# A change to a kernel

A Trainium2 kernel in raw Bass for eight cores. Each change is traced through the code before it is run; then its result is given, and at the end why.

## The inputs

From the reference program:

~~~python
kernel_name = 'mk_flamingo_gated_d4_seqx_r8_6dfb48'
~~~

The reference program's inputs, by name, type and shape, before any split over the cores:

~~~text
x: float32 [4, 512, 128]
ctx_1024: float32 [4, 77, 128]
mask_Bx1xSxS2_if1: int32 [4, 1, 512, 77]
mask_BxS2_bk0: bool [4, 77]
g_xattn: float32 [4]
g_ffn: float32 [4]
L0_xattn_qkv_w: float32 [384, 128]
L0_xattn_qkv_b: float32 [384]
L0_xattn_sa_out_w: float32 [128, 128]
L0_xattn_sa_out_b: float32 [128]
L0_xattn_in_proj_w: float32 [384, 128]
L0_xattn_in_proj_b: float32 [384]
L0_xattn_mha_out_w: float32 [128, 128]
L0_xattn_mha_out_b: float32 [128]
L0_xattn_lin1_w: float32 [512, 128]
L0_xattn_lin1_b: float32 [512]
L0_xattn_lin2_w: float32 [128, 512]
L0_xattn_lin2_b: float32 [128]
L0_xattn_ln1_g: float32 [128]
L0_xattn_ln1_b: float32 [128]
L0_xattn_ln2_g: float32 [128]
L0_xattn_ln2_b: float32 [128]
L0_xattn_ln3_g: float32 [128]
L0_xattn_ln3_b: float32 [128]
L0_ffn_gate_w: float32 [16, 128]
L0_ffn_gate_b: float32 [16]
L0_ffn_We1: float32 [16, 128, 64]
L0_ffn_be1: float32 [16, 64]
L0_ffn_We2: float32 [16, 64, 128]
L0_ffn_be2: float32 [16, 128]
L0_ffn_We3: float32 [16, 128, 64]
L0_ffn_be3: float32 [16, 64]
L0_ffn_ws1: float32 [128, 128]
L0_ffn_bs1: float32 [128]
L0_ffn_ws2: float32 [128, 128]
L0_ffn_bs2: float32 [128]
L0_ffn_ws3: float32 [128, 128]
L0_ffn_bs3: float32 [128]
L1_xattn_Wv: float32 [8, 8]
L1_xattn_Wk: float32 [8, 8]
L1_xattn_Wq: float32 [8, 8]
L1_xattn_Wo: float32 [128, 128]
L1_xattn_bo: float32 [128]
L1_ffn_gate_w: float32 [8, 128]
L1_ffn_gate_b: float32 [8]
L1_ffn_W1: float32 [8, 128, 512]
L1_ffn_b1: float32 [8, 512]
L1_ffn_W2: float32 [8, 512, 128]
L1_ffn_b2: float32 [8, 128]
L2_xattn_ln_x_w: float32 [128]
L2_xattn_ln_x_b: float32 [128]
L2_xattn_ln_l_w: float32 [128]
L2_xattn_ln_l_b: float32 [128]
L2_xattn_Wq: float32 [128, 512]
L2_xattn_Wkv: float32 [128, 1024]
L2_xattn_q_scale: float32 [64]
L2_xattn_k_scale: float32 [64]
L2_xattn_Wo: float32 [512, 128]
L2_xattn_ln_o_w: float32 [128]
L2_xattn_ln_o_b: float32 [128]
L2_ffn_gate_w: float32 [8, 128]
L2_ffn_expert_bias: float32 [8]
L2_ffn_w1: float32 [8, 128, 352]
L2_ffn_w2: float32 [8, 352, 128]
L2_ffn_w3: float32 [8, 128, 352]
L3_xattn_Wq1: float32 [128, 128]
L3_xattn_Wk1: float32 [128, 128]
L3_xattn_Wv1: float32 [128, 128]
L3_xattn_Wq2: float32 [128, 128]
L3_xattn_Wk2: float32 [128, 128]
L3_xattn_Wv2: float32 [128, 128]
L3_xattn_fc1_w: float32 [128, 128]
L3_xattn_fc1_b: float32 [128]
L3_xattn_fc2_w: float32 [128, 128]
L3_xattn_fc2_b: float32 [128]
L3_xattn_ln1_g: float32 [128]
L3_xattn_ln1_b: float32 [128]
L3_xattn_ln2_g: float32 [128]
L3_xattn_ln2_b: float32 [128]
L3_xattn_ln3_g: float32 [128]
L3_xattn_ln3_b: float32 [128]
L3_ffn_W_fc: float32 [512, 128]
L3_ffn_b_fc: float32 [512]
L3_ffn_A_fc: float32 [16, 128]
L3_ffn_B_fc: float32 [512, 16]
L3_ffn_W_proj: float32 [128, 512]
L3_ffn_b_proj: float32 [128]
L3_ffn_A_proj: float32 [16, 512]
L3_ffn_B_proj: float32 [128, 16]
~~~

## The kernel

This version passes the check below. Parts that the changes do not touch are left out, as marked.

~~~python
from contextlib import ExitStack
import concourse.bass as bass
from concourse import mybir
F32 = mybir.dt.float32
I32 = mybir.dt.int32
U8 = mybir.dt.uint8
U16 = mybir.dt.uint16
BF16 = mybir.dt.bfloat16
ALU = mybir.AluOpType
ACT = mybir.ActivationFunctionType
AX = mybir.AxisListType
P = 128
B, T, S2 = 4, 512, 77
# ... lines 14 to 16 left out
J = 2
OWN, OTHER = 0, 1
# ... lines 19 to 23 left out
BLOCKS = (["l0_v", "l0_sa", "l0_q", "l0_k", "l0_mv", "l0_mo"] + [f"l0_up{c}" for c in range(4)]
          + [f"l0_down{c}" for c in range(4)] + ["l0_s1", "l0_s3", "l0_s2"]
          + ["l1_q", "l1_k", "l1_v", "l1_o"]
# ... lines 27 to 39 left out
PAIR_NORMS = ["l0_in", "l0_1", "l0_2", "l0_3", "l0_moe", "l1_in", "l1_moe"]
OWN_NORMS = ["l2_lat", "l2_out", "l2_moe", "l3_in", "l3_1"]
# ... lines 42 to 73 left out
def flamingo_kernel(nc, x, ctx_t, ctx_k, attn_mask, key_mask, earlier, half, gates, blocks, cols, rows, consts, picks, own_values,
                    gate16, be2, l1_gate, l2_gate, We1, We2, We3, W1, W2, w1, w2, w3, A_fc, B_fc, A_proj, B_proj, out):
    with ExitStack() as ctx:
# ... lines 77 to 86 left out
        def bank(j, k):
            return psum[:, 4 * j + k, :]
# ... lines 89 to 113 left out
        def blk(name):
            return blocks_sb[:, BLOCKS.index(name), :]
# ... lines 116 to 128 left out
        XT = [sb(f"XT{j}", [P, T]) for j in range(J)]
        FA = [sb(f"FA{j}", [P, T]) for j in range(J)]
        FB = [sb(f"FB{j}", [P, T]) for j in range(J)]
        FC = [sb(f"FC{j}", [P, T]) for j in range(J)]
# ... lines 133 to 139 left out
        arena = sb("arena", [P, 15104])
        used = [0]
        def take(n, rows_=P):
            a = arena[0:rows_, used[0]:used[0] + n]
            used[0] += n
            assert used[0] <= 15104, used[0]
            return a
# ... lines 147 to 164 left out
        ROUNDS = [(0, 1), (B - 1, B - 2)]
        logits_kept = {}
        OTHERS_STAGES = ["l0_attn", "l0_moe", "l1_attn", "l1_gate"]
        OWN_STAGES = ["l0_attn", "l0_moe", "l1_attn", "l1_moe", "l2_attn", "l2_moe", "l3_attn", "l3_ffn"]
        STAGES = [OTHERS_STAGES, OWN_STAGES]
        def setup_pe(pe):
            pe.wait_ge(loaded, 16 * len(FIRST_LOADS))
            nc.tensor.matmul(psum[:, 0, 0:P], blk("l0_v"), blk("l0_sa"), start=True, stop=True)
            nc.tensor.matmul(psum[:, 0, P:P + 1], blk("l0_sa"), col("l0_bv"), start=True, stop=True)
            nc.tensor.matmul(psum[:, 1, 0:P], blk("l1_k"), blk("l1_q"), start=True, stop=True).then_inc(fold_prod, 1)
# ... lines 175 to 180 left out
        def setup_dve(dve):
# ... lines 182 to 184 left out
            nc.vector.tensor_copy(blk("l0_v"), psum[:, 0, 0:P])
            nc.vector.tensor_tensor(col("l0_bo"), psum[:, 0, P:P + 1], col("l0_bo"), ALU.add)
            nc.vector.tensor_copy(blk("l1_q"), psum[:, 1, 0:P]).then_inc(folded, 1)
# ... lines 188 to 200 left out
        def stages_of(r):
            LAST = r == len(ROUNDS) - 1
# ... lines 203 to 217 left out
            def in_attention(name, j):
                return LAST and name == "l1_moe" and j == OWN
            def norm_bank(name, j, k):
                if LAST and name == "l1_moe":
                    return psum[:, 6 if j == OWN else 2 + k, :]
                return bank(j, k) if name in PAIR_NORMS else own_bank(j, k)
# ... lines 224 to 232 left out
            def pe_keep_warm(dst, n):
                for _ in range(n):
                    nc.tensor.matmul(dst, picks_sb[:, 0:P].bitcast(BF16), picks_sb[:, 0:T].bitcast(BF16),
                                     start=True, stop=True)
            def pe_norm_in(pe, name, j, src, warm=None):
                for t in range(norm_tiles(name)):
                    last = nc.tensor.transpose(norm_bank(name, j, 3)[:, t * P:(t + 1) * P], src[:, t * P:(t + 1) * P], ident)
                last.then_inc(norm_in, 1)
                if j == lanes_of(name)[-1]:
                    if warm is None:
                        warm = PAIR_WARM if name in PAIR_NORMS else OWN_WARM if name in OWN_NORMS else HALF_WARM
                    pe_keep_warm(bank(j, 2) if name in PAIR_NORMS else psum[:, 2, :], warm)
            def pe_norm_out(pe, name, j):
                if in_attention(name, j):
                    pe.wait_ge(norm_xn, norm_tile(name, j, NT - 1))
                for t in range(norm_tiles(name)):
                    pe.wait_ge(norm_xn, norm_tile(name, j, t))
                    last = nc.tensor.transpose(norm_bank(name, j, 2)[:, t * P:(t + 1) * P], XN[j][:, t, :], ident)
                last.then_inc(norm_out, 1)
            def dve_norm_stats(dve, ch, name, j):
                n = norm_tiles(name)
                dve.wait_ge(norm_in, norm(name, j))
                for t in range(n):
                    ch.tag(nc.vector.bn_stats(stats[j][:, t, :], norm_bank(name, j, 3)[:, t * P:(t + 1) * P]))
                ch.settle()
                for t in range(n):
                    ch.tag(nc.vector.bn_aggr(mv[j][:, t, :], stats[j][:, t, :]))
                ch.settle()
                if name == "l2_lat":
                    ins = nc.vector.tensor_scalar(var[j][:, 0:n], mv[j][:, 0:n, 1], 1.0 + EPS, EPS * EPS,
                                                  ALU.mult, ALU.add)
                else:
                    ins = nc.vector.tensor_scalar(var[j][:, 0:n], mv[j][:, 0:n, 1], EPS, None, ALU.add)
                ins.then_inc(norm_var, 1)
            def dve_norm_scale(dve, name, j):
                dve.wait_ge(norm_rstd, norm(name, j))
                for t in range(norm_tiles(name)):
                    nc.vector.tensor_scalar(XN[j][:, t, :], norm_bank(name, j, 3)[:, t * P:(t + 1) * P],
                                            mv[j][:, t, 0:1], rstd[j][:, t:t + 1],
                                            ALU.subtract, ALU.mult).then_inc(norm_xn, 1)
            def dve_norm(dve, ch, name):
                for j in lanes_of(name):
                    dve_norm_stats(dve, ch, name, j)
                for j in lanes_of(name):
                    dve_norm_scale(dve, name, j)
            def pool_norm(pool, name, lanes=None):
                n = norm_tiles(name)
                for j in lanes or lanes_of(name):
                    pool.wait_ge(norm_var, norm(name, j))
                    nc.gpsimd.tensor_tensor(rstd[j][:, 0:n], var[j][:, 0:n], minus_half[:, 0:n], ALU.pow)\
                        .then_inc(norm_rstd, 1)
            def act_norm(act, name, buf, g=None, b=None, lanes=None):
                for j in lanes or lanes_of(name):
                    act.wait_ge(norm_out, norm(name, j))
                    dst = buf[j][:, :] if name in PAIR_NORMS else buf[OWN][:, tokens(j)]
                    src = norm_bank(name, j, 2)
                    if g is None:
                        ins = nc.scalar.activation(dst, src, ACT.Identity)
                    else:
                        ins = nc.scalar.activation(dst, src, ACT.Identity, bias=col(b), scale=col(g))
                    ins.then_inc(norm_T, 1)
# ... lines 294 to 316 left out
            UNITS_OF = {"l0": 2, "l1": 4}
            HEAD_DIM = {"l0": 16, "l1": 8}
            att_units = {"l0": [(j, t, 0) for j in range(J) for t in range(NT)],
                         "l1": [(j, 2 * tp + s, h) for j in range(J) for tp in range(NT // 2) for h in range(2)
                                for s in range(2)]}
            att_base = {"l0": 0, "l1": len(att_units["l0"])}
# ... lines 323 to 326 left out
            k_feat = [take(S2) for _ in range(J)]
# ... lines 328 to 337 left out
            mask_in = [FC[j][:, 0:NT * S2].bitcast(I32) for j in range(J)]
# ... lines 339 to 341 left out
            def pe_keys_values(j, keys, values):
                nc.tensor.matmul(bank(j, 0)[:, 0:S2], keys, ctxT[j][:, :], start=True, stop=True)
                for c in range(CHUNKS):
                    last = nc.tensor.matmul(flat_values(j)[:, c * P:(c + 1) * P], ctx_flat[j][:, c * P:(c + 1) * P],
                                            values, start=True, stop=True)
                return last
            def dve_own_values(j, layer):
                own = own_values_sb[:, ("l0", "l1").index(layer), :].bitcast(BF16)
                return nc.vector.tensor_tensor(v_flat[j].rearrange("p c f -> p (c f)"), flat_values(j), own, ALU.mult)
# ... lines 351 to 361 left out
            def att_done(layer, n):
                return att_base[layer] - (layer == "l1") + n + 1
            def tile_ends(layer):
                if layer == "l0":
                    return {n: n % NT for n in range(J * NT)}
# ... lines 367 to 373 stand in the diff
                    u = base + n
                    if layer == "l0" and n == len(units) // J:
                        pe.wait_ge(l0_act, l0_a("q", 1))
                    if n >= 2:
                        pe.wait_ge(att_centred, u - 1)
                    for q in range(2):
                        h = half * HU + 4 * q
                        dst = psum[:, 2 * (u % 2) + q, 0:4 * S2]
                        if layer == "l1":
# ... lines 383 to 385 left out
                        last = nc.tensor.matmul(dst, Q[j][:, t * P:(t + 1) * P], k_heads[j][:, h * S2:(h + 4) * S2],
# ... lines 387 to 389 left out
                def turn(n):
                    u = base + n
                    if n == last_unit:
                        pe.wait_ge(att_last_normed, 2 * r + 1 + (layer == "l1"))
# ... lines 394 to 402 left out
                def outputs_of(n):
                    j, t = units[n][0], ends[n]
                    b = n // ub
                    if n >= last_unit - 1:
                        pe.wait_ge(att_last_moved, 2 * r + 1 + (layer == "l1"))
                    if n == last_unit:
                        pe.wait_ge(att_moved, att_done(layer, n - 1))
                    elif n == last_unit - 1:
# ... lines 411 to 414 left out
                    for i in range(max(len(chunks) for _, chunks in parts_of)):
                        for g, (half, chunks) in enumerate(parts_of):
                            if i < len(chunks):
                                rows_ = slice(g * GROUP, (g + 1) * GROUP)
                                w = weights_t[(b * ub // 2 + half) % 4]
                                last = nc.tensor.matmul(psum[rows_, 6 + j, t * P:(t + 1) * P],
                                                        v_flat[j][:, chunks[i], rows_], w[:, chunks[i], t % 2 * P:(t % 2 + 1) * P],
# ... lines 422 to 429 stand in the diff
                for n in range(len(units)):
                    if n + RING < len(units):
                        scores(n + RING)
                    turn(n)
                    if n - 1 in ends:
                        outputs_of(n - 1)
                    if n in meanwhile:
                        meanwhile[n]()
# ... lines 438 to 443 left out
            def att_act(act, layer, scale, second_norm=None, meanwhile={}):
                units, base = att_units[layer], att_base[layer]
                def exps(n):
                    u = base + n
                    act.wait_ge(att_centred, u + 1)
                    w = weights[u % RING][:, 0:FLAT]
                    nc.scalar.activation(w, w, ACT.Exp, scale=scale).then_inc(att_exps, 1)
                exps(0)
                if second_norm:
                    second_norm()
                for n in range(1, RING - 1):
                    exps(n)
                for n in range(len(units)):
                    u, g, s = base + n, n // 2, n % 2
                    if n + RING - 1 < len(units):
                        exps(n + RING - 1)
                    if n == len(units) - 2:
                        continue
                    act.wait_ge(att_turned, u + 1)
                    if g >= 4:
                        act.wait_ge(att_pv, tile_outputs(layer, n - 8))
                    nc.scalar.activation(turned_home(n), turned_chunks(layer, n).rearrange("p (c q) -> p c q", q=P), ACT.Copy)\
# ... lines 466 to 472 stand in the diff
                    u = base + n
                    w, m = weights[u % RING][:, 0:FLAT], row_max[u % RING]
                    s = score_banks(u)
                    dve.wait_ge(att_scores, u + 1)
                    if n >= RING:
                        dve.wait_ge(att_turned, u - RING + 1)
                    ch.link(nc.vector.tensor_reduce(m.rearrange("p (b h) -> p b h", b=2), s, AX.X, ALU.max))
# ... lines 480 to 487 stand in the diff
                    u = base + n
                    if n + 2 < len(units):
                        centre(n + 2)
                    dve.wait_ge(att_exps, u + 1)
                    ch.link(nc.vector.tensor_reduce(row_sum[u % RING], by_head(weights[u % RING][:, 0:FLAT]), AX.X, ALU.add))
                    if n >= RING:
                        dve.wait_ge(att_normed, att_done(layer, n - RING))
                    nc.vector.reciprocal(row_inv[u % RING], row_sum[u % RING]).then_inc(att_inv, 1)
                    if n in meanwhile:
                        meanwhile[n]()
                n = len(units) - 1
                w = by_head(weights[(base + n) % RING][:, 0:FLAT])
                ch.settle()
                dve.wait_ge(att_inv, base + n + 1)
                nc.vector.tensor_tensor(w, w, row_inv[(base + n) % RING].unsqueeze(2).to_broadcast([P, HU, S2]), ALU.mult)\
                    .then_inc(att_last_normed, 1)
                dve.wait_ge(att_turned, base + n)
                if n - 1 >= 8:
                    dve.wait_ge(att_pv, tile_outputs(layer, n - 1 - 8))
                nc.vector.tensor_copy(turned_home(n - 1), turned_chunks(layer, n - 1).rearrange("p (c q) -> p c q", q=P))\
                    .then_inc(att_last_moved, 1)
            def att_pool(pool, layer, meanwhile={}):
# ... lines 510 to 512 left out
                for u in range(att_base[layer], att_base[layer] + len(att_units[layer]) - 1):
# ... lines 514 to 517 left out
                    if u - att_base[layer] in meanwhile:
                        meanwhile[u - att_base[layer]]()
            def att_halves(layer):
                return att_base[layer] + len(att_units[layer])
            x_new = rsem("x_new")
            x_blk = Order("l0_attn", "l0_moe", "l1_attn", "l1_moe", "l2_attn", "l2_moe", own=("l3_attn", "l3_ffn"))
            l0_prod = rsem("l0_prod")
            l0_p = Steps(*[(n, j) for n in ("sa", "kv", "q", "mo") for j in range(J)],
# ... lines 526 to 529 left out
            l0_d = Order("r1", "kv", "r2", "r3")
            used[0] = 0
            hidden = [take(4 * T) for _ in range(J)]
            def l0_attn_pe(pe):
                for j in range(J):
                    pe_norm_in(pe, "l0_in", j, XT[j][:, :], 0 if r == 0 else None)
                if r == 0:
                    setup_pe(pe)
                    pe_keep_warm(bank(1, 2), 4)
                    setup_spread_pe(pe)
                    pe.wait_ge(setup_most, 3)
                for j in range(J):
                    pe_norm_out(pe, "l0_in", j)
                pe.wait_ge(folded, 1)
                for j in range(J):
                    pe.wait_ge(norm_T, norm("l0_in", j))
                    nc.tensor.matmul(bank(j, 3), blk("l0_v"), FA[j][:, :], start=True, stop=True).then_inc(l0_prod, 1)
                for j in range(J):
                    pe.wait_ge(l0_dve, l0_d("r1", j))
                    pe_norm_in(pe, "l0_1", j, FC[j][:, :], warm=2)
                pe.wait_ge(ctx_flat_made, J)
                pe.wait_ge(loaded_l0, 16 * len(L0_LOADS))
                for j in range(J):
                    pe_keys_values(j, blk("l0_k"), blk("l0_mv")).then_inc(l0_prod, 1)
                for j in range(J):
                    pe_norm_out(pe, "l0_1", j)
                for j in range(J):
                    pe.wait_ge(norm_T, norm("l0_1", j))
                    nc.tensor.matmul(bank(j, 3), blk("l0_q"), FA[j][:, :], start=True, stop=True).then_inc(l0_prod, 1)
                pe.wait_ge(l0_act, l0_a("q", 0))
                pe.wait_ge(l0_dve, l0_d("kv", 0))
                att_pe(pe, "l0", FB, lambda: pe.wait_ge(l0_dve, l0_d("kv", 1)))
                for j in range(J):
                    pe.wait_ge(l0_act, l0_a("ca", j))
                    nc.tensor.matmul(bank(j, 2), blk("l0_mo"), FC[j][:, :], start=True, stop=True).then_inc(l0_prod, 1)
                for j in range(J):
                    pe.wait_ge(l0_dve, l0_d("r2", j))
                    pe_norm_in(pe, "l0_2", j, FB[j][:, :])
                for j in range(J):
                    pe_norm_out(pe, "l0_2", j)
                def up(j):
                    pe.wait_ge(norm_T, norm("l0_2", j))
                    for c in range(4):
                        last = nc.tensor.matmul(bank(j, c), blk(f"l0_up{c}"), FA[j][:, :], start=True, stop=True)
                    last.then_inc(l0_prod, 1)
                def down(j, chunks):
                    if chunks[0] == 0:
                        pe.wait_ge(l0_act, l0_a("up", j))
                    for c in chunks:
                        last = nc.tensor.matmul(bank(j, 0), blk(f"l0_down{c}"), hidden[j][:, c * T:(c + 1) * T],
# ... lines 580 to 582 left out
                def third_norm(j):
                    pe.wait_ge(l0_dve, l0_d("r3", j))
                    pe_norm_in(pe, "l0_3", j, FB[j][:, :], 0)
# ... lines 586 to 591 left out
                pe_keep_warm(bank(1, 2), FFN_WARM[0])
                pe_norm_out(pe, "l0_3", 0)
                third_norm(1)
                pe_keep_warm(bank(1, 2), FFN_WARM[1])
            def l0_attn_act(act):
                act_norm(act, "l0_in", FA)
                for j in range(J):
                    act.wait_ge(l0_prod, l0_p("kv", j))
                    nc.scalar.activation(k_feat[j], bank(j, 0)[:, 0:S2], ACT.Identity, bias=col("l0_bk"))\
                        .then_inc(l0_act, 1)
                act_norm(act, "l0_1", FA, "ln1_g", "ln1_b")
                for j in range(J):
                    act.wait_ge(l0_prod, l0_p("q", j))
                    nc.scalar.activation(FB[j][:, :], bank(j, 3), ACT.Identity, bias=col("l0_bq")).then_inc(l0_act, 1)
                att_act(act, "l0", 0.25)
                for j in range(J):
                    act.wait_ge(att_pv, att_halves("l0"))
                    nc.scalar.activation(FC[j][:, :], psum[:, 6 + j, :], ACT.Identity, bias=col("l0_bmv")).then_inc(l0_act, 1)
                act_norm(act, "l0_2", FA, "ln2_g", "ln2_b")
                for j in range(J):
                    act.wait_ge(l0_prod, l0_p("up", j))
                    for c in range(4):
                        last = nc.scalar.activation(hidden[j][:, c * T:(c + 1) * T], bank(j, c), ACT.Relu,
                                                    bias=col(f"l0_bup{c}"))
                    last.then_inc(l0_act, 1)
                act_norm(act, "l0_3", FA, "ln3_g", "ln3_b")
            def l0_attn_dve(dve, ch):
                for j in range(J):
                    dve_norm_stats(dve, ch, "l0_in", j)
                if r == 0:
                    setup_dve(dve)
                for j in range(J):
                    dve_norm_scale(dve, "l0_in", j)
# ... lines 625 to 630 left out
                for j in range(J):
                    dve.wait_ge(l0_prod, l0_p("sa", j))
                    nc.vector.scalar_tensor_tensor(FC[j][:, :], bank(j, 3), col("l0_bo"), FA[j][:, :],
                                                   ALU.add, ALU.add).then_inc(l0_dve, 1)
                dve_norm(dve, ch, "l0_1")
                def keys_values(j):
                    dve.wait_ge(l0_act, l0_a("k", j))
                    ch.tag(dve_own_values(j, "l0"))
                    nc.vector.tensor_tensor(k_heads[j][:, 0:HU * S2].rearrange("p (h s) -> p h s", s=S2),
                                            k_feat[j].unsqueeze(1).to_broadcast([P, HU, S2]),
# ... lines 641 to 643 left out
                att_dve(dve, ch, "l0", lambda: keys_values(1))
                for j in range(J):
                    dve.wait_ge(l0_prod, l0_p("mo", j))
                    nc.vector.scalar_tensor_tensor(FB[j][:, :], bank(j, 2), col("l0_bmo"), FA[j][:, :],
                                                   ALU.add, ALU.add).then_inc(l0_dve, 1)
                dve_norm(dve, ch, "l0_2")
                def third_sum(j):
                    dve.wait_ge(l0_prod, l0_p("down", j))
                    nc.vector.scalar_tensor_tensor(FB[j][:, :], bank(j, 0), col("l0_bdown"), FA[j][:, :],
                                                   ALU.add, ALU.add).then_inc(l0_dve, 1)
                def to_x(j):
                    dve.wait_ge(norm_T, norm("l0_3", j))
                    nc.vector.scalar_tensor_tensor(XT[j][:, :], FA[j][:, :], tg_sb[:, 0:1], XT[j][:, :],
                                                   ALU.mult, ALU.add).then_inc(x_new, 1)
                third_sum(0)
                dve_norm_stats(dve, ch, "l0_3", 0)
                dve_norm_scale(dve, "l0_3", 0)
                third_sum(1)
                to_x(0)
                dve_norm_stats(dve, ch, "l0_3", 1)
                dve_norm_stats(dve, ch, "l0_moe", 0)
                dve_norm_scale(dve, "l0_3", 1)
                dve_norm_scale(dve, "l0_moe", 0)
                to_x(1)
                dve_norm_stats(dve, ch, "l0_moe", 1)
                dve_norm_scale(dve, "l0_moe", 1)
            def l0_attn_pool(pool):
                pool_norm(pool, "l0_in")
# ... lines 672 to 676 left out
                pool_norm(pool, "l0_1")
                att_pool(pool, "l0")
                pool_norm(pool, "l0_2")
                pool_norm(pool, "l0_3")
            route_e = rsem("route_e")
            route_x = rsem("route_x")
            route = Order("l0", own=("l1", "l2"))
# ... lines 684 to 747 left out
                for t in range(NT):
                    i = (j * NT + t) * 3 * n
                    last = nc.tensor.transpose(turned(dst, n)[:, t * P:(t + 1) * P], both_parts[:, i:i + 3 * n],
                                               picks_sb[:, 0:P].bitcast(BF16))
                return last
# ... lines 753 to 768 stand in the diff
            l0m_p = Order("gate", "turn")
            l0m_route = rsem("l0m_route")
            l0m_ct = rsem("l0m_ct")
            l0m_early = rsem("l0m_early")
            l0m_pair = rsem("l0m_pair")
            l0m_mid = rsem("l0m_mid")
# ... lines 775 to 777 left out
            l0m_products = [(p, j) for j in range(J) for p in (PAIRS, *range(PAIRS))]
            SECOND, THIRD, TURN = 2, 9, 15
            def product_banks(v):
# ... lines 781 to 784 left out
                return (bank(slot, 0), bank(slot, 1)) if slot < 2 else (bank(0, 2), bank(1, 2))
            def product_waits(v):
                return v - 1 if v < THIRD + 2 or v > TURN + 1 else v - 2
            l0m_units = [(p, j) for j in range(J) for p in range(PAIRS)]
            def spread_bank(u):
                p, j = l0m_units[u]
                return bank(j, (2, 0, 1)[p % 3])
            def l0_moe_pe(pe):
                def norm_begins(j):
                    pe.wait_ge(x_new, x_blk("l0_attn", j))
                    pe_norm_in(pe, "l0_moe", j, XT[j][:, :], 0)
                def gate(j):
                    pe.wait_ge(norm_T, norm("l0_moe", j))
                    pe_logits(pe, bank(j, 2), FA[j], gate16_sb[:, :], 16).then_inc(l0m_prod, 1)
                def products(v):
                    p, j = l0m_products[v]
                    if p < PAIRS:
                        w1_, w3_ = we1_sb[:, 2 * p:2 * p + 2, :], we3_sb[:, 2 * p:2 * p + 2, :]
                    else:
                        w1_, w3_ = blk("l0_s1"), blk("l0_s3")
# ... lines 805 to 811 left out
                def shared(j):
                    pe.wait_ge(l0m_mid, l0m_products.index((PAIRS, j)) + 1)
                    nc.tensor.matmul(bank(j, 3), blk("l0_s2"), m0_shared[j], start=True, stop=False).then_inc(l0m_back, 1)
                def front(u):
# ... lines 816 to 818 left out
                    elif p < 3:
                        pe.wait_ge(l0m_pair, len(l0m_products))
# ... lines 821 to 823 left out
                def back(u):
                    p, j = l0m_units[u]
                    if p == 0:
                        nc.tensor.matmul(bank(j, 3), be2_sb[:, :], combine_f[j], start=False, stop=False)
                    pe.wait_ge(l0m_hid, u + 1)
                    nc.tensor.matmul(bank(j, 3), we2_sb[:, p, :], m0_hid[u % 4], start=False, stop=(p == PAIRS - 1))\
                        .then_inc(l0m_back, 1)
                norm_begins(0)
                pe_keep_warm(bank(1, 0), L0_WARM[0])
                pe_norm_out(pe, "l0_3", 1)
                pe_keep_warm(bank(1, 0), L0_WARM[1])
                norm_begins(1)
                pe_norm_out(pe, "l0_moe", 0)
                pe_keep_warm(bank(1, 0), L0_WARM[2])
# ... lines 838 to 841 left out
                pe_norm_out(pe, "l0_moe", 1)
                products(SECOND)
                gate(1)
                for v in range(SECOND + 1, len(l0m_products)):
# ... lines 846 to 848 left out
                    elif v == 14:
                        shared(1)
                    elif v == TURN:
                        pe.wait_ge(l0m_pair, TURN)
                        for j in range(J):
                            pe.wait_ge(l0m_route, j + 1)
                            pe_turn_combine(pe, bank(j, 2), j, 16).then_inc(l0m_prod, 1)
                for u in range(2):
                    front(u)
                for u in range(len(l0m_units)):
# ... lines 859 to 870 stand in the diff
                    if v == SECOND:
                        act_norm(act, "l0_moe", FA, lanes=(1,))
                    elif v == SECOND + 2:
                        route_exp(act, "l0", 16)
                    elif v == TURN + 1:
                        for i in range(J):
                            act.wait_ge(l0m_prod, l0m_p("turn", i))
                            nc.scalar.activation(combine_t[i], turned(bank(i, 2), 16), ACT.Copy)
                            nc.scalar.activation(combine_f[i], turned(bank(i, 2), 16), ACT.Copy).then_inc(l0m_ct, 1)
                    act.wait_ge(l0m_early, v + 1)
                    if v >= 2:
                        act.wait_ge(l0m_mid, v - 1)
                    name = f"_{p}" if p < PAIRS else ""
                    gate_bank, lin_bank = product_banks(v)
# ... lines 885 to 892 stand in the diff
                route_softmax(dve, ch, "l0", 16)
                sc, s16 = both_score[:, :, :], both_score[:, :, :].rearrange("p t (g i) -> p (t g) i", i=4)
                ch.link(nc.vector.tensor_tensor(sc, both_logit[:, :, :],
                                                rows_sb[:, 0:16].unsqueeze(1).to_broadcast([P, JT, 16]), ALU.add))
# ... lines 897 to 912 left out
                for j in range(J):
                    ch.tag(nc.vector.tensor_scalar(XT[j][:, :], XT[j][:, :], gated_bias[:, 0:1], None, ALU.add))
                def to_x(j):
                    dve.wait_ge(l0m_back, J + PAIRS * (j + 1))
                    nc.vector.scalar_tensor_tensor(XT[j][:, :], bank(j, 3), tg_sb[:, 4:5], XT[j][:, :],
                                                   ALU.mult, ALU.add).then_inc(x_new, 1)
                for u, (p, j) in enumerate(l0m_units):
                    dve.wait_ge(l0m_mid, l0m_products.index((p, j)) + 1)
                    dve.wait_ge(l0m_front, u + 1)
# ... lines 922 to 934 stand in the diff
                for v, (p, j) in enumerate(l0m_products):
# ... lines 936 to 945 stand in the diff
            l1_a = Order("k", "ca")
            l1_dve = rsem("l1_dve")
            l1_keys = rsem("l1_keys")
            def l1_head_keys(eng, j):
                return eng.tensor_tensor(k_heads[j].rearrange("p (h s) -> p h s", s=S2),
                                         k_feat[j].unsqueeze(1).to_broadcast([P, 16, S2]),
                                         const("heads8").unsqueeze(2).to_broadcast([P, 16, S2]), ALU.mult)
            def l1_out_bank(j):
                return psum[:, 4, :] if LAST and j == OTHER else bank(j, 2) if not LAST else psum[:, 6, :]
            def l1_out_pe(pe, j):
                pe.wait_ge(l1_act, l1_a("ca", j))
                nc.tensor.matmul(l1_out_bank(j), blk("l1_o"), FC[j][:, :], start=True, stop=True).then_inc(l1_prod, 1)
            def l1_heads_act(act, j):
                act.wait_ge(att_pv, att_base["l1"] + len(att_units["l1"]) // J * (j + 1))
                nc.scalar.activation(FC[j][:, :], psum[:, 6 + j, :], ACT.Copy).then_inc(l1_act, 1)
            def l1_add_dve(dve, j):
                dve.wait_ge(l1_prod, l1_p("o", j))
# ... lines 963 to 975 stand in the diff
                def second_batch():
                    normed(1)
# ... lines 978 to 984 stand in the diff
                def own_norm_in():
# ... lines 986 to 1001 stand in the diff
                    act_norm(act, "l1_moe", FA, lanes=(OWN,))
# ... lines 1003 to 1024 stand in the diff
                    ch.settle()
                    for j in range(J):
                        l1_add_dve(dve, j)
# ... lines 1028 to 1034 stand in the diff
            E8 = 8
            EARLY = 7
            l1m_prod = rsem("l1m_prod")
            l1m_p = Order("gate", own=("count", "turn"))
            l1m_route = rsem("l1m_route")
# ... lines 1040 to 1053 left out
            before = sb("before", [P, 2, NT + 1, E8])
# ... lines 1055 to 1067 left out
            def l1_gate_pe(pe):
                pe.wait_ge(loaded_later, 16 * len(LATER_LOADS))
                for j in PAIR:
                    pe.wait_ge(x_new, x_blk("l1_attn", j))
                    pe_norm_in(pe, "l1_moe", j, XT[j][:, :])
                for j in PAIR:
                    pe_norm_out(pe, "l1_moe", j)
                for j in PAIR:
                    pe.wait_ge(norm_T, norm("l1_moe", j))
# ... lines 1077 to 1081 left out
            def l1_moe_pe(pe):
                pe.wait_ge(loaded_later, 16 * len(LATER_LOADS))
                pe.wait_ge(norm_T, norm("l1_moe", OWN))
# ... lines 1085 to 1102 left out
                def back(e):
# ... lines 1104 to 1106 left out
                    elif e >= 2:
# ... lines 1108 to 1120 left out
                pe.wait_ge(x_new, x_blk("l1_attn", OTHER))
                pe_norm_in(pe, "l1_moe", OTHER, XT[OTHER][:, :], 0)
                back(0)
                pe_norm_out(pe, "l1_moe", OTHER)
                front(2)
                pe.wait_ge(norm_T, norm("l1_moe", OTHER))
# ... lines 1127 to 1146 left out
            def l1_gate_act(act):
                act_norm(act, "l1_moe", FA)
            def l1_moe_act(act):
                for e in range(E8):
# ... lines 1151 to 1156 left out
                    if e >= EARLY:
                        if e >= EARLY + 2:
                            act.wait_ge(l1m_sum, e - 1)
                        last = nc.scalar.activation(m1_w[e % 2], psum[:, 4 + e % 2, :], ACT.Copy)
                    last.then_inc(l1m_act, 1)
                    if e == 2:
                        act.wait_ge(route_e, route("l1"))
                        nc.scalar.activation(all_logit[:, :, :], all_logit[:, :, :], ACT.Exp).then_inc(route_x, 1)
                    elif e == 4:
                        act.wait_ge(l1m_prod, l1m_p("turn"))
                        nc.scalar.activation(combine_t[OWN][0:3 * E8, :], turned(route_bank(OWN), E8), ACT.Copy)\
# ... lines 1168 to 1172 left out
                    if e == 1:
                        act_norm(act, "l1_moe", FA, lanes=(OTHER,))
# ... lines 1175 to 1180 left out
            def l1_gate_dve(dve, ch):
                dve_norm(dve, ch, "l1_moe")
                for j in PAIR:
                    l1_keep_logits(dve, j, route_bank(j))
            def l1_moe_dve(dve, ch):
                l1_keep_logits(dve, OWN, psum[:, 6, :])
                l1_add_dve(dve, OTHER)
                dve_norm_stats(dve, ch, "l1_moe", OTHER)
                dve_norm_scale(dve, "l1_moe", OTHER)
# ... lines 1190 to 1197 left out
                dve.wait_ge(route_x, route("l1"))
# ... lines 1199 to 1224 left out
                ch.link(nc.vector.tensor_scalar(place, place, float(CAP), None, ALU.is_le))
# ... lines 1226 to 1230 left out
                for e in range(E8):
                    if e == 3:
                        context_norm_begin(dve, ch)
                    elif e == 4:
# ... lines 1235 to 1237 left out
                    dst = FB[j][:, :] if e == 0 else m1_part[e % 2]
# ... lines 1239 to 1246 left out
                    if e > 0:
                        ch.link(ins)
                        ins = nc.vector.tensor_tensor(FB[j][:, :], FB[j][:, :], m1_part[e % 2], ALU.add)
                    ins.then_inc(l1m_sum, 1)
                dve.wait_ge(l1m_sum, E8)
                for h in range(2):
                    x = XT[j][:, tokens(h)]
                    nc.vector.scalar_tensor_tensor(x, FB[j][:, tokens(h)], tg_sb[:, 5:6], x, ALU.mult, ALU.add)\
                        .then_inc(x_new, 1)
# ... lines 1256 to 1323 left out
            def l2_attn_pe(pe):
                j = OWN
                for h in range(2):
                    pe.wait_ge(x_new, x_blk("l1_moe", h))
                    pe_norm_in(pe, "l2_lat", h, XT[j][:, tokens(h)])
                pe.wait_ge(cn_xn, 1)
                nc.tensor.transpose(psum[:, 5, 0:S2], ctx_tok[:, :], ident[0:S2, 0:S2]).then_inc(cn_out, 1)
                for h in range(2):
                    pe_norm_out(pe, "l2_lat", h)
                def queries():
                    for t in range(NT):
                        pe.wait_ge(norm_T, norm("l2_lat", t // (NT // 2)))
                        nc.tensor.matmul(psum[:, t, :], FB[j][:, t * P:(t + 1) * P], blk4("l2_q0"),
                                         start=True, stop=True).then_inc(l2_q, 1)
                def project(c, h):
                    pe.wait_ge(l2_on, 2 * c + h + 1)
                    return nc.tensor.matmul(projected(h), blk(f"l2_o{c}"), o_t[:, c, tokens(h)],
# ... lines 1341 to 1350 left out
                def values(kc, bank_):
                    lhs = FB[j][:, key_cols(kc)] if kc < 4 else kv_ctx[:, :]
                    nc.tensor.matmul(psum[0:key_rows(kc), bank_, :], lhs, blk4("l2_v0"),
                                     start=True, stop=True).then_inc(l2_v, 1)
                values(0, V_BANKS[0])
                values(1, V_BANKS[1])
                for c in range(4):
                    if c >= 2:
                        pe.wait_ge(l2_kact, c - 1)
                    nc.tensor.matmul(psum[:, 4 + c % 2, :], blk(f"l2_k{c}"), FB[j][:, :], start=True, stop=True)\
                        .then_inc(l2_k, 1)
                    if c == 0:
                        pe.wait_ge(l2_vw, 2)
                        for d in range(4):
                            last = nc.tensor.matmul(psum[:, 6, d * S2:(d + 1) * S2], blk(f"l2_k{d}"), kv_ctx[:, :],
# ... lines 1366 to 1438 left out
            def l2_attn_act(act):
# ... lines 1440 to 1486 left out
                for h in range(2):
                    act.wait_ge(l2_y, h + 1)
                    nc.scalar.activation(FA[j][:, tokens(h)], projected(h), ACT.Copy).then_inc(l2_yT, 1)
# ... lines 1490 to 1503 left out
            def l2_attn_dve(dve, ch):
# ... lines 1505 to 1543 left out
                for h in range(2):
                    dve.wait_ge(norm_T, norm("l2_out", h))
                    x = XT[j][:, tokens(h)]
                    nc.vector.scalar_tensor_tensor(x, FB[j][:, tokens(h)], tg_sb[:, 2:3], x, ALU.mult, ALU.add)\
                        .then_inc(x_new, 1)
# ... lines 1549 to 1642 left out
            def l2_moe_pe(pe):
                j = OWN
                for h in range(2):
                    pe.wait_ge(x_new, x_blk("l2_attn", h))
# ... lines 1647 to 1693 left out
            def l2_moe_act(act):
# ... lines 1695 to 1699 left out
                nc.scalar.activation(combine_t[j][0:3 * E8, :], turned(psum[:, 5, :], E8), ACT.Copy).then_inc(l2m_ct, 1)
# ... lines 1701 to 1706 left out
            def l2_moe_dve(dve, ch):
# ... lines 1708 to 1743 left out
                for h in range(2):
                    x = XT[j][:, tokens(h)]
                    nc.vector.scalar_tensor_tensor(x, psum[:, 6, tokens(h)], tg_sb[:, 6:7], x, ALU.mult, ALU.add)\
                        .then_inc(x_new, 1)
# ... lines 1748 to 1790 left out
            def l3_attn_pe(pe):
                fa, fb, fc = FA[OWN], FB[OWN], FC[OWN]
                for h in range(2):
                    pe.wait_ge(x_new, x_blk("l2_moe", h))
# ... lines 1795 to 1862 left out
                nc.tensor.matmul(mine_bank[1][:, 0:1], blk("l3_q2"), token0, start=True, stop=True).then_inc(l3_prod, 1)
# ... lines 1864 to 1878 left out
                nc.tensor.matmul(mine_bank[0], blk("l3_f1"), fa[:, MINE], start=True, stop=True).then_inc(l3_prod, 1)
                pe.wait_ge(l3_act, l3_a("f1"))
                nc.tensor.matmul(mine_bank[1], blk("l3_f2"), fc[:, MINE], start=True, stop=True).then_inc(l3_prod, 1)
                added("l3_3", "r3", 0)
                pe_norm_out(pe, "l3_3", 0)
            def l3_attn_act(act):
# ... lines 1885 to 1887 left out
                nc.scalar.activation(v2, psum[0:S2, 4, P:2 * P], ACT.Copy).then_inc(l3_kept, 1)
                act_norm(act, "l3_in", FA)
                for h in range(2):
                    act.wait_ge(l3_prod, l3_p("qk", h))
                    nc.scalar.activation(fb[:, tokens(h)], own_bank(h, 0), ACT.Copy)
                    nc.scalar.activation(fc[:, tokens(h)], own_bank(h, 1), ACT.Copy).then_inc(l3_act, 1)
                act.wait_ge(l3_first, V)
                nc.scalar.activation(v1.rearrange("p t n -> p (t n)"), psum[:, 7, :], ACT.Copy).then_inc(l3_kept, 1)
# ... lines 1896 to 1917 left out
                nc.scalar.activation(fb[:, MINE], mine_bank[0], ACT.Copy).then_inc(l3_act, 1)
# ... lines 1919 to 1921 left out
                nc.scalar.activation(p2, mine_bank[0][0:S2, :], ACT.Copy).then_inc(l3_act, 1)
# ... lines 1923 to 1926 left out
            def l3_attn_dve(dve, ch):
# ... lines 1928 to 1983 left out
                nc.vector.scalar_tensor_tensor(x[:, MINE], fa[:, MINE], tg_sb[:, 3:4], x[:, MINE],
                                               ALU.mult, ALU.add).then_inc(x_new, 1)
# ... lines 1986 to 1993 left out
            def l3_ffn_pe(pe):
                pe.wait_ge(x_new, x_blk("l3_attn"))
# ... lines 1996 to 2014 left out
            def l3_ffn_dve(dve, ch):
# ... lines 2016 to 2020 left out
                nc.vector.scalar_tensor_tensor(FC[OWN][:, MINE], psum[:, 0, 0:HALF], gate, FB[OWN][:, MINE],
                                               ALU.mult, ALU.add).then_inc(x_new, 1)
# ... lines 2023 to 2027 left out
            def next_loads_sp(sp, following):
                sp.wait_ge(l1_prod, l1_p("o", J - 1))
                following["contexts"](sp)
                for j in PAIR:
                    sp.wait_ge(norm_in, norm("l1_moe", j))
                    following["batch"](sp, j)
            def store_sp(sp):
                sp.wait_ge(x_new, x_blk("l3_ffn"))
                sp.dma_start(out, FC[OWN][:, MINE]).then_inc(outputs, 16)
                sp.wait_ge(outputs, 16)
            def load_x(sp, j):
                sp.dma_start(XT[j][:, :], x[ROUNDS[r][j]]).then_inc(x_in, 16)
# ... lines 2040 to 2086 left out
        SP, PE, ACTIVATION, DVE, POOL = range(5)
# ... lines 2088 to 2212 left out
    for core in range(CORES):
# ... lines 2214 to 2229 left out
~~~

## The check

Each version is built for the chip and then run in the instruction-level simulator with its race detector on. The run must end, and the outputs must be finite and agree with the reference within bounds. A version can fail by a data race, a semaphore race, a deadlock, NaN or inf, wrong values, a read of memory that it has not written, or a refusal by the build. The simulator fills memory that was never written with NaN and refuses most reads of bytes that still belong to an earlier tile.

## Change 1, to the kernel above

~~~diff
--- before.py
+++ after.py
@@ -367,7 +367,7 @@
                 return {n: att_units["l1"][n][1] for n in range(len(att_units["l1"])) if att_units["l1"][n][2] == 1}
             def by_head(w):
                 return w.rearrange("p (h s) -> p h s", s=S2)
-            def att_pe(pe, layer, Q, second_batch, meanwhile={}, begins=None):
+            def att_pe(pe, layer, Q, second_batch, meanwhile={}):
                 units, base, ub = att_units[layer], att_base[layer], UNITS_OF[layer]
                 def scores(n):
                     j, t, half = units[n]
@@ -422,8 +422,6 @@
                                                         start=(i == 0), stop=(i == len(chunks) - 1))
                     last.then_inc(att_pv, ub // 2)
                 for n in range(RING):
-                    if n == 2 and begins:
-                        begins()
                     scores(n)
                 second_batch()
                 pe.wait_ge(att_padded, 1 if layer == "l0" else 2)
@@ -466,7 +464,7 @@
                         .then_inc(att_moved, 1)
                     if n in meanwhile:
                         meanwhile[n]()
-            def att_dve(dve, ch, layer, second_batch, meanwhile={}, begins=None):
+            def att_dve(dve, ch, layer, second_batch, meanwhile={}):
                 units, base = att_units[layer], att_base[layer]
                 def centre(n):
                     j, t, half = units[n]
@@ -480,8 +478,6 @@
                     nc.vector.tensor_tensor(by_bank(w), s, m.rearrange("p (b h) -> p b h", b=2).unsqueeze(3)
                                             .to_broadcast([P, 2, 4, S2]), ALU.subtract).then_inc(att_centred, 1)
                 centre(0)
-                if begins:
-                    begins()
                 centre(1)
                 second_batch()
                 for n in range(len(units)):
@@ -753,16 +749,15 @@
             used[0] = 0
             combine_t = [take(T // 2, 48).bitcast(BF16) for _ in range(J)]
             combine_f = [take(T, 48) for _ in range(J)]
-            m0_mid = [None, [take(T) for _ in range(8)]]
+            m0_gate = [take(T) for _ in range(2)]
+            m0_lin = [take(T) for _ in range(2)]
+            m0_mid = [[take(T) for _ in range(8)] for _ in range(J)]
+            m0_shared = [FC[j][:, :] for j in range(J)]
+            m0_hid = [FB[0][:, :], FB[1][:, :], FC[0][:, :], FC[1][:, :]]
             pair_sums = take(4 * JT * 6)
             group_sc = take(4 * JT)
             group_a = take(4 * JT)
             group_b = take(4 * JT)
-            m0_mid[0] = [take(T) for _ in range(8)]
-            m0_gate = [take(T) for _ in range(2)]
-            m0_lin = [take(T) for _ in range(2)]
-            m0_shared = [FC[j][:, :] for j in range(J)]
-            m0_hid = [FB[0][:, :], FB[1][:, :], FC[0][:, :], FC[1][:, :]]
             assert used[0] <= CTX_AT
             PAIRS = 8
             l0m_prod = rsem("l0m_prod")
@@ -859,12 +854,8 @@
                     if u + 2 < len(l0m_units):
                         front(u + 2)
                     back(u)
-                    if u == PAIRS + 1:
-                        pe.wait_ge(x_new, x_blk("l0_moe", 0))
-                        pe_norm_in(pe, "l1_in", 0, XT[0][:, :], 0)
-                    elif u == PAIRS + 2:
+                    if u == PAIRS + 2:
                         pe_keys_values(0, blk("l1_q"), blk("l1_v")).then_inc(l1_prod, 1)
-                pe_norm_out(pe, "l1_in", 0)
             def l0_moe_act(act):
                 act_norm(act, "l0_moe", FA, lanes=(0,))
                 for v, (p, j) in enumerate(l0m_products):
@@ -885,8 +876,6 @@
                     nc.scalar.activation(m0_gate[v % 2], gate_bank, ACT.Silu, bias=col("be1" + name if name else "bs1"))
                     nc.scalar.activation(m0_lin[v % 2], lin_bank, ACT.Identity,
                                          bias=col("be3" + name if name else "bs3")).then_inc(l0m_pair, 1)
-                l1_keys_act(act, 0)
-                act_norm(act, "l1_in", FA, lanes=(0,))
             def l0_moe_dve(dve, ch):
                 dve.wait_ge(l0m_prod, l0m_p("gate", J - 1))
                 route_centre(ch, "l0", lambda j: token_logits(bank(j, 2), 16), 16)
@@ -922,13 +911,8 @@
                     if u >= 2:
                         dve.wait_ge(l0m_back, J if u < 4 else J + u - 3)
                     nc.vector.tensor_tensor(m0_hid[u % 4], spread_bank(u), m0_mid[j][p], ALU.mult).then_inc(l0m_hid, 1)
-                    if u == PAIRS:
+                    if u == PAIRS + 1:
                         to_x(0)
-                    elif u == PAIRS + 3:
-                        dve_norm_stats(dve, ch, "l1_in", 0)
-                    elif u == PAIRS + 5:
-                        dve_norm_scale(dve, "l1_in", 0)
-                l1_values_dve(dve, 0).then_inc(l1_dve, 1)
                 to_x(1)
             def l0_moe_pool(pool):
                 pool_norm(pool, "l0_moe")
@@ -936,10 +920,6 @@
                     pool.wait_ge(l0m_pair, v + 1)
                     dst = m0_mid[j][p] if p < PAIRS else m0_shared[j]
                     nc.gpsimd.tensor_tensor(dst, m0_gate[v % 2], m0_lin[v % 2], ALU.mult).then_inc(l0m_mid, 1)
-                pool_norm(pool, "l1_in", (0,))
-                pool.wait_ge(l0m_mid, len(l0m_products))
-                pool.wait_ge(l1_act, l1_a("k", 0))
-                l1_head_keys(nc.gpsimd, 0).then_inc(l1_keys, 1)
             l1_prod = rsem("l1_prod")
             l1_p = Order("kv", "o")
             l1_act = rsem("l1_act")
@@ -963,13 +943,15 @@
                 nc.vector.scalar_tensor_tensor(XT[j][:, :], l1_out_bank(j), tg_sb[:, 1:2], XT[j][:, :],
                                                ALU.mult, ALU.add).then_inc(x_new, 1)
             def l1_attn_pe(pe):
-                def second_begins():
-                    pe.wait_ge(x_new, x_blk("l0_moe", 1))
-                    pe_norm_in(pe, "l1_in", 1, XT[1][:, :], 0)
-                    pe_keys_values(1, blk("l1_q"), blk("l1_v")).then_inc(l1_prod, 1)
+                for j in range(J):
+                    pe.wait_ge(x_new, x_blk("l0_moe", j))
+                    pe_norm_in(pe, "l1_in", j, XT[j][:, :], warm=12)
+                    if j == 0:
+                        pe_keys_values(1, blk("l1_q"), blk("l1_v")).then_inc(l1_prod, 1)
                 def normed(j):
-                    if j == 1:
-                        pe_norm_out(pe, "l1_in", j)
+                    pe_norm_out(pe, "l1_in", j)
+                    if j == 0:
+                        pe_keep_warm(bank(1, 2), 6)
                     pe.wait_ge(norm_T, norm("l1_in", j))
                     pe.wait_ge(l1_dve, j + 1)
                     pe.wait_ge(l1_keys, j + 1)
@@ -978,7 +960,7 @@
                     pe.wait_ge(l1_keys, 2)
                 normed(0)
                 if not LAST:
-                    att_pe(pe, "l1", FA, second_batch, begins=second_begins)
+                    att_pe(pe, "l1", FA, second_batch)
                     for j in range(J):
                         l1_out_pe(pe, j)
                     return
@@ -986,16 +968,13 @@
                     pe.wait_ge(x_new, x_blk("l1_attn", OWN))
                     pe_norm_in(pe, "l1_moe", OWN, XT[OWN][:, :])
                 att_pe(pe, "l1", FA, second_batch, {10: lambda: l1_out_pe(pe, OWN), 12: own_norm_in,
-                                                    15: lambda: pe_norm_out(pe, "l1_moe", OWN)},
-                       second_begins)
-            def l1_keys_act(act, j):
-                act.wait_ge(l1_prod, l1_p("kv", j))
-                nc.scalar.activation(k_feat[j], bank(j, 0)[:, 0:S2], ACT.Copy).then_inc(l1_act, 1)
+                                                    15: lambda: pe_norm_out(pe, "l1_moe", OWN)})
             def l1_attn_act(act):
-                def second_norm():
-                    l1_keys_act(act, 1)
-                    act_norm(act, "l1_in", FA, lanes=(1,))
-                att_act(act, "l1", 1.0 / float(P) ** 0.5, second_norm,
+                for j in range(J):
+                    act.wait_ge(l1_prod, l1_p("kv", j))
+                    nc.scalar.activation(k_feat[j], bank(j, 0)[:, 0:S2], ACT.Copy).then_inc(l1_act, 1)
+                act_norm(act, "l1_in", FA, lanes=(0,))
+                att_act(act, "l1", 1.0 / float(P) ** 0.5, lambda: act_norm(act, "l1_in", FA, lanes=(1,)),
                         {9: lambda: l1_heads_act(act, OWN)} if LAST else {})
                 if LAST:
                     l1_heads_act(act, OTHER)
@@ -1003,22 +982,24 @@
                 else:
                     for j in range(J):
                         l1_heads_act(act, j)
-            def l1_values_dve(dve, j):
-                dve.wait_ge(l1_act, l1_a("k", j))
-                return dve_own_values(j, "l1")
             def l1_attn_dve(dve, ch):
+                for j in range(J):
+                    dve_norm_stats(dve, ch, "l1_in", j)
+                dve_norm_scale(dve, "l1_in", 0)
                 def bias(j):
                     ch.tag(nc.vector.tensor_scalar(XT[j][:, :], XT[j][:, :], gated_bias[:, 1:2], None, ALU.add))
-                def second_begins():
-                    dve_norm_stats(dve, ch, "l1_in", 1)
+                def values(j):
+                    dve.wait_ge(l1_act, l1_a("k", j))
+                    return dve_own_values(j, "l1")
+                values(0).then_inc(l1_dve, 1)
+                dve_norm_scale(dve, "l1_in", 1)
                 def second_batch():
-                    dve_norm_scale(dve, "l1_in", 1)
-                    l1_values_dve(dve, 1).then_inc(l1_dve, 1)
+                    values(1).then_inc(l1_dve, 1)
                     if LAST:
                         bias(OWN)
                 att_dve(dve, ch, "l1", second_batch,
                         {11: lambda: l1_add_dve(dve, OWN), 13: lambda: dve_norm_stats(dve, ch, "l1_moe", OWN),
-                         14: lambda: dve_norm_scale(dve, "l1_moe", OWN)} if LAST else {}, second_begins)
+                         14: lambda: dve_norm_scale(dve, "l1_moe", OWN)} if LAST else {})
                 bias(OTHER)
                 if not LAST:
                     bias(OWN)
@@ -1028,7 +1009,9 @@
                 else:
                     ch.settle()
             def l1_attn_pool(pool):
-                pool_norm(pool, "l1_in", (1,))
+                pool.wait_ge(l1_act, l1_a("k", 0))
+                l1_head_keys(nc.gpsimd, 0).then_inc(l1_keys, 1)
+                pool_norm(pool, "l1_in")
                 pool.wait_ge(l1_act, l1_a("k", 1))
                 l1_head_keys(nc.gpsimd, 1).then_inc(l1_keys, 1)
                 att_pool(pool, "l1", {13: lambda: pool_norm(pool, "l1_moe", (OWN,))} if LAST else {})
~~~

### Trace

1. Hunks in order.
 - `att_pe` and `att_dve` lose `begins`, which ran between `scores(1)` and `scores(2)`, and between `centre(0)` and `centre(1)`.
 - The l0_moe arena now runs gate, lin, `m0_mid[0]`, `m0_mid[1]`, then the sums.
 - `l0_moe_pe` drops the early `l1_in` norm of batch 0 and keeps `pe_keys_values(0)` at u == 10.
 - `l0_moe_act` drops keys 0 and norm 0.
 - `l0_moe_dve` moves `to_x(0)` to u == 9 and drops the stats, scale and values of batch 0.
 - `l0_moe_pool` drops norm 0, the `l0m_mid` wait and head keys 0.
 - The `l1_attn_*` functions take these over, all but the `l0m_mid` wait, with warm matmuls into `bank(1, 2)`.

2. Arena offsets, in fp32 columns.
 - `combine_t` is 0..512 and `combine_f` 512..1536.
 - New: gate 1536..2560, lin 2560..3584, `m0_mid[0]` 3584..7680, `m0_mid[1]` 7680..11776. With JT = 8 the sums add 192 + 96, ending at 12064.
 - Old: `m0_mid[1]` 1536..5632, sums to 5920, `m0_mid[0]` to 10016, gate and lin to 12064.
 The total is equal, so `assert used[0] <= CTX_AT` is unaffected.

3. Does an early l1 write hit a live `m0_mid[1]` tile? ACT writes `k_feat[0]` after `l1_p("kv", 0)`. PE issues that after `back(10)`, which waited `l0m_hid >= 11`. DVE has then read u = 0..10, meaning all of `m0_mid[0]` and `m0_mid[1][0..2]`, columns 7680..9216. Tiles p = 3..7, at 9216..11776, may still be unread. Pool then writes `k_heads[0]` (16*77 = 1232 columns) after `l1_a("k", 0)` alone. The attention takes around `k_feat` are left out, so their absolute place is not printed. The old layout gives a bound: the same early Pool write there followed the same kv chain, with the later tiles of old `m0_mid[1]` live up to 5632 and `combine_t[1]` at 256..512 still to be read by later fronts. A 1232-column tile fits above 5632, or below those later tiles. For a tile above 5632 the new layout is safe if it lies below 9216 or above 11776. Sizes suggest something: four weight buffers of 640 and four turned buffers of 1280 total 7680, then two `k_feat` of 77, so `k_heads[0]` would be 7834..9066. That falls exactly in the three retired tiles, and would explain the index `PAIRS + 2`. This is an inference from sizes, so the point stays a residual risk.

4. What about `k_heads[1]` and `k_feat[1]`? ACT waits kv 1. PE now issues kv 1 in `l1_attn_pe` after `back(15)`, which waited `l0m_hid >= 16`, so every `m0_mid` read is complete. Head keys 1 follow `l1_a("k", 1)`. They are ordered wherever they lie.

5. The removed `pool.wait_ge(l0m_mid, len(l0m_products))`: can Pool overwrite bytes that its own earlier instructions touch? Consecutive Pool instructions are no barrier between Q7 cores. For u <= 10 the chain `l0m_mid` to DVE to `l0m_hid` to PE to kv 0 to ACT to Pool covers products through (2,1), index 12, hence mid >= 13. Later products write `m0_mid[1][3..7]` and read gate/lin below 3584. `k_heads[0]`, if above 5632, misses gate and lin in the new order, and the other overlap is the question of step 3. For writes after k 1, hid 16 covers all 18 products.

6. PSUM, l0_moe tail. kv 0 writes `bank(0, 0)` and the flat values of batch 0. Spread reads of batch 0 ended with hid 8, so those banks are free. `to_x(0)` reads bank 3 after `l0m_back >= 2 + 8 = 10`, which is `back(7)`. DVE has issued hid 10 by then and PE needs only hid 8 for `back(7)`, so no cycle forms.

7. PSUM, start of l1_attn. For j = 0 PE waits `x_blk("l0_moe", 0)` and transposes into bank 3, whose reader `to_x(0)` has finished. kv 1 writes `bank(1, 0)` = bank 4 and its flat values; all batch 1 spread reads ended with hid 16. DVE may still be reading bank 7 in `to_x(1)`; a different bank. For j = 1, x_new covers that read before bank 7 is written.

8. Can warm = 12 into `bank(1, 2)`, bank 6, destroy flat values of batch 1? The mapping is left out. In l0, `pe_keys_values` runs for both j and then `pe_norm_out` fills the whole of `bank(j, 2)` before DVE has read the values, since PE does not wait there. The values therefore cannot occupy `bank(j, 2)`. The six warm matmuls in `normed(0)` hit bank 6 too, before `pe_norm_out` of batch 1 writes it; no other engine reads bank 6 then.

9. Scores. Base is 8, so n = 0 writes banks 0,1 and n = 1 banks 2,3. `normed(0)` waited `norm_T` (ACT read of bank 2), the `norm_xn` tiles (DVE read of bank 3) and `l1_dve >= 1` (values of batch 0 in banks 0,1, themselves after ACT's k 0 read). `second_batch` runs `normed(1)`, whose `l1_dve >= 2` and `norm_T` free banks 4 to 7 before `turn(0)` and the outputs.

10. Deadlock.
 - DVE order: `to_x(1)`, stats 0, stats 1, scale 0, values 0, scale 1, centre 0, centre 1, values 1.
 - Stats 1 needs the PE transpose after `to_x(1)`, already issued.
 - Scale 0 needs Pool: k 0, head keys 0, then the norms of lanes 0 and 1. k 0 depends only on kv 0.
 - ACT: k 0, k 1 (kv 1 needs x_new 0 only), norm 0, `exps(0)`, norm 1.
 - PE `scores(2)` waits `att_centred` of centre 0, and `scores(3)`, if RING reaches it, that of centre 1; DVE blocks on neither `second_batch`.
 - `normed(1)` needs norm 1 on ACT after `exps(0)`, which needs centre 0.
 Every wait has an earlier producer.

11. Counts. `norm_in`, `norm_var`, `norm_rstd`, `norm_xn`, `norm_out` and `norm_T` each still get lane 0 and then lane 1 for `l1_in`. `l1_prod` gets kv 0 then kv 1, and `l1_act` k 0 then k 1. `l1_keys` and `l1_dve` reach 2, each incremented by one engine. `l1_keys_act` and `l1_values_dve` have no remaining callers among the printed lines.

12. XT and FA. `bias(OWN)` writes XT after DVE waited both `norm_in` values, so the transposes have read it. `act_norm` into `FA[0]` follows `norm_out`, issued after all l0_moe products. `values` takes PSUM and SBUF operands, one PSUM tensor, so the operand is legal.

13. Weighing. No wait cycle, count mismatch or PSUM conflict was found. The riskiest access is Pool's early `k_heads[0]` write against DVE's late `m0_mid[1]` reads; the line that would close it is `pe.wait_ge(l0m_hid, u + 1)` at u = 10, provided the tile ends by 9216. The sizes fit that. The forecast is a pass, with a data race as the alternative.

Verdict before the run: it passes the check (chance of passing: 85 in 100).

### Result

The version failed with a data race.

~~~text
RaceCondition: Single-core race (core 0)
WRITE(arena) without proper synchronization with prior op READ(arena) which is DVE instruction #246, but this WRITE is only synchronized with DVE instructions through #244.
Prior Instruction I-4448 : DVE TensorTensor wait:S[l0m_back_0]>=11 out=[dt.float32@FB0_set:[[512, 128], [1, 512]]] in=[dt.float32@psum_set+2048:[[4096, 128], [1, 512]], dt.float32@arena_set+9728:[[15104, 128], [1, 512]]] op=AluOpType.mult  update:S[l0m_hid_0]++1
Current Instruction I-192 :  PL TensorTensor wait:S[l1_act_0]>=1 out=[dt.float32@arena_set+10080:[[15104, 128], [1, 1232]]] in=[dt.float32@arena_set+7680:[[15104, 128], [0, 16], [1, 77]], dt.float32@consts_sb_set+520:[[1078, 128], [1, 16], [0, 77]]] op=AluOpType.mult  update:S[l1_keys_0]++1
~~~

## Trying a fix

Pool's `l1_keys` write, `k_heads[0]` at columns 10080..11312, overlaps DVE's read of 9728..10240. That read is u = 12: `m0_mid[1]` now starts at 7680, so 9728 is p = 4; `l0m_back_0 >= 11` and FB0 agree. `k_heads[0]` crosses p = 4..7, read by u = 12..15. `l1_act >= 1` follows kv 0, issued after `back(10)`, which proves only `l0m_hid >= 11`. Step 3 named this pair but guessed 7834..9066 from sizes. The reordered takes put `m0_mid[1]` under the early write, where gate and lin stood, and the dropped `l0m_mid` wait guarded only those. Pool must wait for all 16 `l0m_hid` counts; this keeps the new layout. `k_feat[0]` at 7680 touches only p = 0, already read; head keys 1 follow `back(15)`.

~~~diff
--- before.py
+++ after.py
@@ -1010,4 +1010,5 @@
                     ch.settle()
             def l1_attn_pool(pool):
+                pool.wait_ge(l0m_hid, len(l0m_units))
                 pool.wait_ge(l1_act, l1_a("k", 0))
                 l1_head_keys(nc.gpsimd, 0).then_inc(l1_keys, 1)
~~~

`l0m_hid >= 16` follows DVE's last `m0_mid` read, and that read waited for Pool's last product, so both reads and earlier writes under `k_heads[0]` are covered. No count or space total changes. DVE reaches u = 15 without any l1 count, so no wait cycle arises. The remaining risk is a second fault behind the first, in the left-out takes or PSUM mappings; the printed waits show none, so a pass is likely. Chance of passing: 89 in 100.

The patched version passed the check.

The run confirms that waiting for all 16 `l0m_hid` counts closes the race and that the check finds no second fault; it was not run on a chip. The patch cures the fault and adds no spare count, since the keys reach tile p = 7. It gives up the overlap of head keys 0 with u = 11..15, of which u = 12..15 read tiles under the keys. Issuing `pe_keys_values(0)` after the `l0_moe_pe` loop would order the write too, but delays kv 0 as well.

## Why change 1 failed

The deciding rule is that a buffer reused across engines needs a wait, or a chain of waits, that orders the new write after the last read of its bytes; it rests on the code's semaphores and the race message. Before the change placement protected these reads: `m0_mid[1]` lay at 1536..5632 and `m0_mid[0]` ended at 10016, both below the keys. A chip could be harmed as well: its engines run unsynchronized, so Pool could overwrite values that DVE has yet to multiply.

The trace in hindsight. Step 3 went wrong. It framed the right hazard, then placed `k_heads[0]` from guessed sizes and let that fit weigh towards a pass.

Step 5 held printed evidence and did not use it. The kernel before the change had `pool.wait_ge(l0m_mid, len(l0m_products))` directly ahead of the head keys. That wait counts Pool products and cannot protect DVE's tile reads, so its likely use was an overlap with gate and lin, then at 10016..12064. Keys that reach there end beyond step 3's limit of 9216, and would be safe only from 11776 up, while `m0_mid[1][4..7]` now fills 9728..11776. Step 5 instead said that the keys miss gate and lin in the new order, without asking what the wait had been for.

Step 13 named this access as the riskiest, yet forecast a pass on the guessed placement. The patched version needs no guess about it: it waits for every spread before the keys are written.

To carry over. When scratch tiles are reordered while a later stage's early writes still depend on partly finished reads, ask what each removed wait protected: it hints at where the early write lands, and that range has to be tested against the tiles now placed there.
